# Step table of the stair passes stored as 16-bit (tile, bucket) pairs instead of packed 32-bit words

A Trainium2 kernel in raw Bass, reviewed for correctness before it was run.

## The reference

~~~python
import numpy as np
import jax
import jax.numpy as jnp
def _softmax(x, axis=-1):
    return jax.nn.softmax(x, axis=axis)
def _gelu(x):
    return jax.nn.gelu(x, approximate=True)
def _silu(x):
    return jax.nn.silu(x)
def _sigmoid(x):
    return jax.nn.sigmoid(x)
def _layernorm(x, axis=-1, eps=1e-05):
    m = jnp.mean(x, axis=axis, keepdims=True)
    v = jnp.var(x, axis=axis, keepdims=True)
    return (x - m) / jnp.sqrt(v + eps)
def _scatter_add(tgt, idx, src, axis=0):
    return tgt.at[idx].add(src)
def _segment_sum(src, seg, n):
    return jax.ops.segment_sum(src, seg, n)
kernel_name = 'mk_gnn_resnorm_d4_gnn_r32_1c2ccd'
def setup_inputs(seed: int=0):
    np.random.seed(seed)
    _w = jnp.asarray
    def _rec_inputs():
        import jax
        import jax.numpy as jnp
        _gk = jax.random.key(seed)
        x = -0.000202 + 1 * jax.random.normal(jax.random.fold_in(_gk, 1), (50000, 64), jnp.float32)
        src = jax.random.randint(jax.random.fold_in(_gk, 2), (50000,), 0, 50000, jnp.int32)
        dst = jnp.minimum((50000 * jax.random.uniform(jax.random.fold_in(_gk, 3), (50000,)) ** 2.0).astype(jnp.int32), 49999)
        _o = jnp.argsort(dst, stable=True)
        src = src[_o]
        dst = dst[_o]
        edge_type_8 = jax.random.randint(jax.random.fold_in(_gk, 13), (50000,), 0, 8, jnp.int32)
        edge_weight1 = jax.random.uniform(jax.random.fold_in(_gk, 14), (50000, 1), jnp.float32, 0.0, 0.999999)
        return (x, src, dst, edge_type_8, edge_weight1)
    x, src, dst, edge_type_8, edge_weight1 = _rec_inputs()
    def _L0_gnn_setup():
        import jax, jax.numpy as jnp
        import numpy as np
        N_NODES = 3125
        N_EDGES = 50000
        D_FEAT = 64
        key = jax.random.key(seed)
        k1, k2 = jax.random.split(key)
        x = jax.random.normal(k1, (N_NODES, D_FEAT), dtype=jnp.float32)
        edge_index = jax.random.randint(k2, (2, N_EDGES), 0, N_NODES, dtype=jnp.int64)
        return {'x': x, 'edge_index': edge_index}
    _L0_gnn_all = _L0_gnn_setup()
    _L0_gnn_in = {k: v for k, v in _L0_gnn_all.items() if k in ()}
    del _L0_gnn_all
    def _L1_gnn_setup():
        import jax, jax.numpy as jnp
        import numpy as np
        N_NODE = 50000
        N_EDGE = 31250
        IN_CH = 64
        HID_CH = 64
        NUM_REL = 8
        key = jax.random.key(seed)
        k1, k2, k3, k4 = jax.random.split(key, 4)
        x = jax.random.normal(k1, (N_NODE, IN_CH), dtype=jnp.float32)
        W = jax.random.normal(k2, (NUM_REL, IN_CH, HID_CH), dtype=jnp.float32)
        edge_index = jax.random.randint(k3, (2, N_EDGE), 0, N_NODE, dtype=jnp.int64)
        rel = jax.random.randint(k4, (N_EDGE,), 0, NUM_REL, dtype=jnp.int64)
        return {'x': x, 'W': W, 'edge_index': edge_index, 'rel': rel, 'num_node': N_NODE, 'num_edge': N_EDGE}
    _L1_gnn_all = _L1_gnn_setup()
    _L1_gnn_in = {k: v for k, v in _L1_gnn_all.items() if k in ('W',)}
    del _L1_gnn_all
    def _L2_gnn_setup():
        import jax, jax.numpy as jnp
        import numpy as np
        N_NODES = 50000
        N_EDGES = 25000
        NODE_NF = 64
        HIDDEN_NF = 128
        def _linear_params(key, fan_in, fan_out):
            kw, kb = jax.random.split(key)
            bound = 1.0 / np.sqrt(fan_in)
            W = jax.random.uniform(kw, (fan_in, fan_out), minval=-bound, maxval=bound, dtype=jnp.float32)
            b = jax.random.uniform(kb, (fan_out,), minval=-bound, maxval=bound, dtype=jnp.float32)
            return (W, b)
        key = jax.random.key(seed)
        ks = jax.random.split(key, 8)
        h = jax.random.normal(ks[0], (N_NODES, NODE_NF), dtype=jnp.float32)
        row = jax.random.randint(ks[1], (N_EDGES,), 0, N_NODES)
        col = jax.random.randint(ks[2], (N_EDGES,), 0, N_NODES)
        dist = jax.random.uniform(ks[3], (N_EDGES, 1), dtype=jnp.float32)
        eW1, eb1 = _linear_params(ks[4], 2 * NODE_NF + 1, HIDDEN_NF)
        eW2, eb2 = _linear_params(ks[5], HIDDEN_NF, HIDDEN_NF)
        nW1, nb1 = _linear_params(ks[6], HIDDEN_NF + NODE_NF, HIDDEN_NF)
        nW2, nb2 = _linear_params(ks[7], HIDDEN_NF, NODE_NF)
        return {'h': h, 'row': row, 'col': col, 'dist': dist, 'eW1': eW1, 'eb1': eb1, 'eW2': eW2, 'eb2': eb2, 'nW1': nW1, 'nb1': nb1, 'nW2': nW2, 'nb2': nb2}
    _L2_gnn_all = _L2_gnn_setup()
    _L2_gnn_in = {k: v for k, v in _L2_gnn_all.items() if k in ('eW1', 'eb1', 'eW2', 'eb2', 'nW1', 'nb1', 'nW2', 'nb2')}
    del _L2_gnn_all
    def _L3_gnn_setup():
        import jax, jax.numpy as jnp
        import numpy as np
        N = 3125
        E = 50000
        D = 64
        def _gcn_conv(x, src, dst, W, b, n):
            h = x @ W
            deg = jax.ops.segment_sum(jnp.ones(src.shape, x.dtype), dst, num_segments=n)
            dinv = jnp.where(deg > 0, jax.lax.rsqrt(deg), 0.0)
            norm = dinv[src] * dinv[dst]
            msg = h[src] * norm[:, None]
            return jax.ops.segment_sum(msg, dst, num_segments=n) + b
        key = jax.random.key(seed)
        ks = jax.random.split(key, 8)
        s = 1.0 / np.sqrt(D)
        return {'x': jax.random.normal(ks[0], (N, D), dtype=jnp.float32), 'edge_index': jax.random.randint(ks[1], (2, E), 0, N, dtype=jnp.int32), 'W1': jax.random.normal(ks[2], (D, D), dtype=jnp.float32) * s, 'b1': jnp.zeros((D,), dtype=jnp.float32), 'W2': jax.random.normal(ks[3], (D, D), dtype=jnp.float32) * s, 'b2': jnp.zeros((D,), dtype=jnp.float32), 'W_emb': jax.random.normal(ks[4], (D, D), dtype=jnp.float32) * s, 'b_emb': jnp.zeros((D,), dtype=jnp.float32)}
    _L3_gnn_all = _L3_gnn_setup()
    _L3_gnn_in = {k: v for k, v in _L3_gnn_all.items() if k in ('W1', 'b1', 'W2', 'b2', 'W_emb', 'b_emb')}
    del _L3_gnn_all
    return {'x': x, 'src': src, 'dst': dst, 'edge_type_8': edge_type_8, 'edge_weight1': edge_weight1, 'L1_gnn_W': _L1_gnn_in['W'], 'L2_gnn_eW1': _L2_gnn_in['eW1'], 'L2_gnn_eb1': _L2_gnn_in['eb1'], 'L2_gnn_eW2': _L2_gnn_in['eW2'], 'L2_gnn_eb2': _L2_gnn_in['eb2'], 'L2_gnn_nW1': _L2_gnn_in['nW1'], 'L2_gnn_nb1': _L2_gnn_in['nb1'], 'L2_gnn_nW2': _L2_gnn_in['nW2'], 'L2_gnn_nb2': _L2_gnn_in['nb2'], 'L3_gnn_W1': _L3_gnn_in['W1'], 'L3_gnn_b1': _L3_gnn_in['b1'], 'L3_gnn_W2': _L3_gnn_in['W2'], 'L3_gnn_b2': _L3_gnn_in['b2'], 'L3_gnn_W_emb': _L3_gnn_in['W_emb'], 'L3_gnn_b_emb': _L3_gnn_in['b_emb']}
def reference(x, src, dst, edge_type_8, edge_weight1, L1_gnn_W, L2_gnn_eW1, L2_gnn_eb1, L2_gnn_eW2, L2_gnn_eb2, L2_gnn_nW1, L2_gnn_nb1, L2_gnn_nW2, L2_gnn_nb2, L3_gnn_W1, L3_gnn_b1, L3_gnn_W2, L3_gnn_b2, L3_gnn_W_emb, L3_gnn_b_emb):
    import jax
    import jax.numpy as jnp
    def _L0_gnn_ref(x, edge_index):
        import jax, jax.numpy as jnp
        import numpy as np
        N_NODES = 3125
        N_EDGES = 50000
        D_FEAT = 64
        row, col = (edge_index[0], edge_index[1])
        n = x.shape[0]
        deg = jax.ops.segment_sum(jnp.ones(row.shape[0], dtype=x.dtype), row, num_segments=n)
        deg_inv_sqrt = jnp.where(deg > 0, jax.lax.rsqrt(jnp.maximum(deg, 1.0)) * jnp.where(deg > 0, 1.0, 0.0), 0.0)
        deg_inv_sqrt = jnp.where(deg > 0, jax.lax.rsqrt(jnp.maximum(deg, 1.0)), 0.0)
        norm = deg_inv_sqrt[row] * deg_inv_sqrt[col]
        msgs = x[col] * norm[:, None]
        out = jax.ops.segment_sum(msgs, row, num_segments=n)
        return out
    def _L1_gnn_ref(x, W, edge_index, rel, num_node, num_edge):
        import jax, jax.numpy as jnp
        import numpy as np
        N_NODE = 50000
        N_EDGE = 31250
        IN_CH = 64
        HID_CH = 64
        NUM_REL = 8
        src = edge_index[0, :num_edge]
        dst = edge_index[1, :num_edge]
        r = rel[:num_edge]
        xw = jnp.einsum('ni,rih->rnh', x, W)
        transformed = xw[r, src]
        out = jax.ops.segment_sum(transformed, dst, num_segments=num_node)
        return out
    def _L2_gnn_ref(h, row, col, dist, eW1, eb1, eW2, eb2, nW1, nb1, nW2, nb2):
        import jax, jax.numpy as jnp
        import numpy as np
        N_NODES = 50000
        N_EDGES = 25000
        NODE_NF = 64
        HIDDEN_NF = 128
        def _linear_params(key, fan_in, fan_out):
            kw, kb = jax.random.split(key)
            bound = 1.0 / np.sqrt(fan_in)
            W = jax.random.uniform(kw, (fan_in, fan_out), minval=-bound, maxval=bound, dtype=jnp.float32)
            b = jax.random.uniform(kb, (fan_out,), minval=-bound, maxval=bound, dtype=jnp.float32)
            return (W, b)
        edge_in = jnp.concatenate([h[row], h[col], dist], axis=1)
        e = jax.nn.silu(edge_in @ eW1 + eb1)
        e = jax.nn.silu(e @ eW2 + eb2)
        agg = jax.ops.segment_sum(e, row, num_segments=h.shape[0])
        node_in = jnp.concatenate([h, agg], axis=1)
        out = jax.nn.silu(node_in @ nW1 + nb1) @ nW2 + nb2
        return out
    def _L3_gnn_ref(x, edge_index, W1, b1, W2, b2, W_emb, b_emb):
        import jax, jax.numpy as jnp
        import numpy as np
        N = 3125
        E = 50000
        D = 64
        def _gcn_conv(x, src, dst, W, b, n):
            h = x @ W
            deg = jax.ops.segment_sum(jnp.ones(src.shape, x.dtype), dst, num_segments=n)
            dinv = jnp.where(deg > 0, jax.lax.rsqrt(deg), 0.0)
            norm = dinv[src] * dinv[dst]
            msg = h[src] * norm[:, None]
            return jax.ops.segment_sum(msg, dst, num_segments=n) + b
        n = x.shape[0]
        loop = jnp.arange(n, dtype=edge_index.dtype)
        src = jnp.concatenate([edge_index[0], loop])
        dst = jnp.concatenate([edge_index[1], loop])
        h = jax.nn.relu(_gcn_conv(x, src, dst, W1, b1, n))
        out = _gcn_conv(h, src, dst, W2, b2, n)
        return out + (x @ W_emb + b_emb)
    edge_index = jnp.stack([src, dst])
    x = _layernorm(x + _L0_gnn_ref(x, edge_index), axis=-1)
    x = _layernorm(x + _L1_gnn_ref(x, L1_gnn_W, edge_index, edge_type_8, 50000, 50000), axis=-1)
    x = _layernorm(x + _L2_gnn_ref(x, src, dst, edge_weight1, L2_gnn_eW1, L2_gnn_eb1, L2_gnn_eW2, L2_gnn_eb2, L2_gnn_nW1, L2_gnn_nb1, L2_gnn_nW2, L2_gnn_nb2), axis=-1)
    x = _layernorm(x + _L3_gnn_ref(x, edge_index, L3_gnn_W1, L3_gnn_b1, L3_gnn_W2, L3_gnn_b2, L3_gnn_W_emb, L3_gnn_b_emb), axis=-1)
    return x
_drawn_inputs = setup_inputs
def setup_inputs(seed=0):
    import zlib
    import numpy as np
    out = dict(_drawn_inputs(seed))
    spreads = {'L3_gnn_b1': (0.0, 0.1), 'L3_gnn_b2': (0.0, 0.1), 'L3_gnn_b_emb': (0.0, 0.1)}
    factors = {'edge_weight1': 8.0,
     'L2_gnn_eW1': 3.441,
     'L2_gnn_eb1': 8.0,
     'L2_gnn_eW2': 3.321,
     'L2_gnn_eb2': 8.0,
     'L2_gnn_nb1': 4.553}
    for name, (base, spread) in spreads.items():
        noise = np.random.default_rng([zlib.crc32(name.encode()), seed]).standard_normal(out[name].shape)
        drawn = base * np.exp(spread * noise) if base else spread * noise
        out[name] = jnp.asarray(drawn.astype(out[name].dtype))
    for name, factor in factors.items():
        out[name] = (out[name] * factor).astype(out[name].dtype)
    return out
~~~

## The kernel before

This version passed the check below.

Parts that the change does not touch are left out, as marked.

~~~python
import itertools
import numpy as np
import concourse.bass as bass
from concourse import mybir
from contextlib import ExitStack
F32 = mybir.dt.float32
F16 = mybir.dt.float16
BF16 = mybir.dt.bfloat16
I32 = mybir.dt.int32
U16 = mybir.dt.uint16
ALU = mybir.AluOpType
ACT = mybir.ActivationFunctionType
AX = mybir.AxisListType
P = 128
N = 50000
D = 64
HID = 128
REL = 8
QUAD = 4
QUADS = 98
ROUNDS = QUADS // 2
QE = QUAD * P
FULLQ = N // QE
RESTQ = N - FULLQ * QE
T = QUADS * QUAD
NR = P * T
PADKEY = NR - 1
CH = 28
CHUNKS = T // CH
CROUNDS = CHUNKS // 2
CW = CH * D
LASTP = P - 1
LASTT = N - LASTP * T
EPS = 1e-5
XPARTS = 8
XC = T // XPARTS
XW = XC * D
GS = 16
GROUPS = 49
STEPS = GS * GROUPS
BL = 8
BH = 49
BANKS = 49
RING = 4
SLOTS = 8
UNIT = 28
PARTS = 7
PARTT = T // PARTS
PART = T // QUAD
UQ = UNIT // QUAD
HELD = 128
BATCHES = T // SLOTS
HS = GS // 2
HOTS = 3
AHEAD = 64
XR = 8
XCHUNKS = 7
KS = STEPS // 7
WHELD = 64
WSLOTS = WHELD // SLOTS
# ... lines 61 to 78 left out
def prepare(nc, K, src, dst, rel, ew, x, xp):
    with ExitStack() as ctx:
        def sb(name, shape, dt=F32):
            return ctx.enter_context(nc.sbuf_tensor(f"pre_{name}", shape, dt))
        sems = []
        def sem(name):
            sems.append(ctx.enter_context(nc.semaphore(f"pre_{name}")))
# ... lines 86 to 94 left out
        p_t = [ctx.enter_context(nc.psum_tensor(f"pre_p_t{k}", [P, QUAD, P], F32)) for k in range(4)]
# ... lines 96 to 108 left out
        def _(pool):
# ... lines 110 to 119 left out
            nc.gpsimd.affine_select(out=K["after"][:, :], in_=K["after"][:, :],
                                    compare_op=ALU.is_gt, fill=0.0, base=0, pattern=[[1, P]],
                                    channel_multiplier=-1).then_inc(s_const, 1)
            nc.gpsimd.iota(iotai[:, :], [[1, STEPS]], base=0, channel_multiplier=0).then_inc(s_const, 1)
            nc.gpsimd.iota(slotsi[:, :], [[PART, QUAD]], base=0, channel_multiplier=1).then_inc(s_const, 1)
            nc.gpsimd.iota(bucketi[:, :], [[1, BL]], base=0, channel_multiplier=BL).then_inc(s_const, 1)
# ... lines 126 to 207 left out
class Sorter:
# ... lines 209 to 264 left out
    def step(self, dve, op):
        self.n += 1
        op.then_inc(self.sem("pre"), 1)
        dve.wait_ge(self.sem("pre"), self.n)
    def dve_digits(self, dve):
        nc = self.nc
        self.n = 0
        self.step(dve, nc.vector.tensor_copy(self.lowi[:, :], self.low))
        nc.vector.tensor_copy(self.low16[:, :], self.low).then_inc(self.sem("pre"), 1)
        nc.vector.tensor_scalar(self.bhi[:, :], self.lowi[:, :], 3, None, ALU.logical_shift_right
                                ).then_inc(self.sem("pre"), 1)
        self.n += 2
        self.step(dve, nc.vector.tensor_scalar(self.bli[:, :], self.lowi[:, :], BL - 1, None, ALU.bitwise_and))
        nc.vector.tensor_copy(self.bhb[:, :], self.bhi[:, :]).then_inc(self.sem("pre"), 1)
        self.n += 1
        self.step(dve, nc.vector.tensor_copy(self.blb[:, :], self.bli[:, :]))
# ... lines 281 to 320 left out
    def dve_starts(self, dve):
# ... lines 322 to 326 left out
        self.step(dve, nc.vector.tensor_tensor(self.starts[:, :], self.ends[:, :], self.total[:, :], ALU.subtract))
        nc.vector.tensor_copy(self.prior[:, 0, :], self.starts[:, :]).then_inc(self.sem("pre"), 1)
        self.n += 1
        for l in range(BL):
            nc.vector.tensor_tensor_scan(self.prior[:, 1:T, l], K["ones"][0:BH, 0:T - 1], self.counts[:, 0:T - 1, l],
                                         self.starts[:, l:l + 1], ALU.mult, ALU.add).then_inc(self.sem("pre"), 1)
        self.n += BL
        dve.wait_ge(self.sem("pre"), self.n)
    def dve_split(self, dve):
        nc, prior16 = self.nc, self.order["prior16"]
        self.step(dve, nc.vector.tensor_scalar(self.upper, self.prior[:, :, :], 8, None, ALU.logical_shift_right))
        self.step(dve, nc.vector.tensor_copy(prior16[:, :, 0, :], self.upper))
        self.step(dve, nc.vector.tensor_scalar(self.upper, self.prior[:, :, :], 255, None, ALU.bitwise_and))
        nc.vector.tensor_copy(prior16[:, :, 1, :], self.upper).then_inc(self.sem("prior"), 1)
    def dve_passed(self, dve):
# ... lines 342 to 346 left out
        nc.vector.tensor_scalar(self.groupi[:, 0:1], self.endi[:, BL - 1:BL], 4, None, ALU.logical_shift_right
                                ).then_inc(self.sem("pre"), 1)
        self.n += 1
        self.step(dve, nc.vector.tensor_scalar(self.groupi[:, 1:3], self.endi[:, BL // 2 - 1:BL:BL // 2], 3, None,
# ... lines 351 to 375 left out
    def dve_table(self, dve):
        nc, K, order = self.nc, self.K, self.order
        dve.wait_ge(self.sem("pgroup"), 1)
        nc.vector.tensor_copy(order["banks"][0:1, 0:BANKS], self.p_steps[0:1, 192:192 + BANKS])
        if "halves" in order:
            nc.vector.tensor_copy(order["half_banks"][0:1, :, :], self.p_steps[0:1, 256:384].rearrange(
# ... lines 382 to 387 left out
        for half in range(2):
            dve.wait_ge(self.sem("pj"), half + 1)
            part = slice(half * T, (half + 1) * T)
            self.step(dve, nc.vector.tensor_copy(order["keys"][:, part], self.p_j[half][:, 0:T]))
        steps_j = order["keys"]
        nc.vector.tensor_scalar(self.clipped[:, :], steps_j[0:1, :], float(T - 1), None, ALU.min
                                ).then_inc(self.sem("pre"), 1)
        self.n += 1
        self.step(dve, nc.vector.tensor_tensor(self.steps_i[:, :], K["iota"][0:1, :], steps_j[0:1, :], ALU.subtract))
        nc.vector.tensor_scalar(self.within[:, :], self.clipped[:, :], 4 * BL - 1, None, ALU.bitwise_and
                                ).then_inc(self.sem("pre"), 1)
        self.n += 1
        if "halves" in order:
            expand = order["expand"][:, :]
            self.step(dve, nc.vector.tensor_copy(expand, self.steps_i[:, :]))
            self.step(dve, nc.vector.tensor_scalar(expand, expand, RING * BL - 1, None, ALU.bitwise_and))
            nc.vector.tensor_scalar(expand, expand, 6, None, ALU.logical_shift_left).then_inc(self.sem("pre"), 1)
            self.n += 1
            buckets = order["table"][:, :]
            self.step(dve, nc.vector.tensor_scalar(buckets, self.clipped[:, :], 22, None, ALU.logical_shift_left))
            self.step(dve, nc.vector.tensor_tensor(expand, expand, buckets, ALU.bitwise_or))
            halves = order["halves"][0:1, :, :]
            half_i = self.steps_i[:, :].rearrange("p (g k) -> p g k", k=HS)
            half_c = self.clipped[:, :].rearrange("p (g k) -> p g k", k=HS)
            nc.vector.tensor_scalar(halves[:, :, 0:1], half_i[:, :, HS - 1:HS], 1.0, None, ALU.add)
            self.step(dve, nc.vector.tensor_scalar(self.clipped[:, :], self.clipped[:, :], 2, None,
                                                   ALU.logical_shift_right))
            nc.vector.tensor_scalar(halves[:, :, 1:2], half_c[:, :, HS - 1:HS], 1.0, None, ALU.add
                                    ).then_inc(self.sem("pre"), 1)
            self.n += 1
            dve.wait_ge(self.sem("pre"), self.n)
        self.step(dve, nc.vector.tensor_scalar(self.clipped[:, :], self.clipped[:, :], 1 if "halves" in order else 3,
                                               None, ALU.logical_shift_right))
        gates = order["gates"][0:1, :, :]
        rows_i = self.steps_i[:, :].rearrange("p (g k) -> p g k", k=GS)
        rows_c = self.clipped[:, :].rearrange("p (g k) -> p g k", k=GS)
        nc.vector.tensor_scalar(gates[:, :, 0:1], rows_i[:, :, GS - 1:GS], 1.0, None, ALU.add)
        nc.vector.tensor_scalar(gates[:, :, 1:2], rows_c[:, :, GS - 1:GS], 1.0, None, ALU.add)
        self.step(dve, nc.vector.tensor_copy(order["table"][:, :], self.steps_i[:, :]))
        self.step(dve, nc.vector.tensor_scalar(order["table"][:, :], order["table"][:, :], HELD - 1, None,
                                               ALU.bitwise_and))
        self.step(dve, nc.vector.tensor_scalar(order["table"][:, :], order["table"][:, :], 6, None,
                                               ALU.logical_shift_left))
        self.step(dve, nc.vector.tensor_scalar(self.within[:, :], self.within[:, :], 22, None,
                                               ALU.logical_shift_left))
        nc.vector.tensor_tensor(order["table"][:, :], self.within[:, :], order["table"][:, :], ALU.bitwise_or
                                ).then_inc(self.sem("steps"), 1)
    def dve_payload(self, dve):
        nc, K, place = self.nc, self.K, self.place
        other, third, extra = self.payload
        nc.vector.tensor_copy(place[:, :, 0], flat(K[other])).then_inc(self.sem("place"), 1)
        nc.vector.scalar_tensor_tensor(out=place[:, :, 1], in0=self.low, scalar=float(P), in1=self.high,
                                       op0=ALU.mult, op1=ALU.add).then_inc(self.sem("place"), 1)
        if third == "rel":
            nc.vector.scalar_tensor_tensor(out=place[:, :, 2], in0=flat(K["src"]), scalar=float(REL),
                                           in1=flat(K["rel"]), op0=ALU.mult, op1=ALU.add
                                           ).then_inc(self.sem("place"), 1)
        else:
            nc.vector.tensor_copy(place[:, :, 2], flat(K[third])).then_inc(self.sem("place"), 1)
        if extra is None:
            nc.vector.memset(place[:, :, 3], 0).then_inc(self.sem("place"), 1)
        else:
            nc.vector.tensor_copy(place.bitcast(F32)[:, :, 3], flat(K[extra])).then_inc(self.sem("place"), 1)
    def dve_rank(self, dve, q):
        h = q % 2
# ... lines 453 to 463 left out
    def dve_unit(self, dve, u):
# ... lines 465 to 480 left out
        dve.wait_ge(s_pos, m + 4)
        nc.vector.tensor_scalar(self.tile[:, :], self.posi[:, :], 7, None, ALU.logical_shift_right).then_inc(s_pos, 1)
        nc.vector.tensor_scalar(self.lane[:, :], self.posi[:, :], P - 1, None, ALU.bitwise_and).then_inc(s_pos, 1)
        dve.wait_ge(s_pos, m + 6)
        nc.vector.scalar_tensor_tensor(out=self.target[:, part], in0=self.lane[:, :], scalar=float(T),
                                       in1=self.tile[:, :], op0=ALU.mult, op1=ALU.add).then_inc(s_pos, 1)
        dve.wait_ge(s_pos, m + 7)
        nc.vector.sem_inc(s_pos, 1)
        nc.vector.sem_inc(self.sem("target"), 1)
    def pe_spread(self, pe, q):
        n = len(self.p_k)
# ... lines 492 to 504 left out
    def pe_lookup(self, pe, q):
# ... lines 506 to 510 left out
        for j in range(QUAD):
            t = q * QUAD + j
            at = (t % UNIT) * 2 * BL
            mm = self.nc.tensor.matmul(self.p_v[u % len(self.p_v)][:, at:at + 2 * BL], self.hott[h][:, j, :],
                                       self.order["prior16"][:, t, :, :].rearrange("p c l -> p (c l)"),
                                       start=True, stop=True)
# ... lines 517 to 533 left out
def order_sources(nc, K, sort, x, y):
    with ExitStack() as ctx:
        def sb(name, shape, dt=F32):
            return ctx.enter_context(nc.sbuf_tensor(f"s_{name}", shape, dt))
        def ps(name, shape):
            return ctx.enter_context(nc.psum_tensor(f"s_{name}", shape, F32))
        def sem(name):
            return sort.sem(name)
        HC = CH // 2
# ... lines 543 to 547 left out
        NX = 4
        LAG = 2
# ... lines 550 to 582 left out
        HCHUNKS = T // HC
# ... lines 584 to 736 left out
def stair_pass(nc, label, K, order, column, source, sums, fresh=None, sort=None, extra=None, turned=None,
               start=None, scale=None):
    with ExitStack() as ctx:
        def sb(name, shape, dt=F32):
            return ctx.enter_context(nc.sbuf_tensor(f"{label}_{name}", shape, dt))
        def ps(name, shape):
            return ctx.enter_context(nc.psum_tensor(f"{label}_{name}", shape, F32))
        sems = []
        def sem(name):
            sems.append(ctx.enter_context(nc.semaphore(f"stair_{name}")))
# ... lines 747 to 807 left out
        def _(pool):
            if fresh is not None:
                pool.wait_ge(s_index, 1)
            for i in range(T):
                if i >= HELD and i % SLOTS == 0:
                    pool.wait_ge(s_room, (i - HELD) // SLOTS + 1)
                if i >= SLOTS:
                    pool.wait_ge(s_land[i % SLOTS], before + 16 * (i // SLOTS))
# ... lines 816 to 820 left out
        def _(sp):
# ... lines 822 to 824 left out
            for b in range(BATCHES):
                if HELD // SLOTS <= b + 1 < BATCHES:
                    used = sp.value_load(order["used"][0:1, b + 1 - HELD // SLOTS:b + 2 - HELD // SLOTS],
                                         min_val=1, max_val=GROUPS)
                    sp.wait_ge(s_group, used)
                    sp.sem_inc(s_room, 1)
                for i in range(b * SLOTS, (b + 1) * SLOTS):
                    sp.wait_ge(s_land[i % SLOTS], before + 16 * (i // SLOTS + 1))
                    sp.sem_inc(s_ready, 1)
                if turned is not None and b == 12:
                    sp.wait_ge(s_keyt, 2)
# ... lines 836 to 839 left out
        def _(dve):
# ... lines 841 to 861 left out
            dve.wait_ge(s_nodes, 1)
            for g in range(GROUPS):
                if g >= 2:
                    dve.wait_ge(s_group, g - 1)
                nc.vector.tensor_tensor(hot[g % 2][:, :, :], bc(nodes[:, 0:P].unsqueeze(1), [P, GS, P]),
                                        bc(order["keys"][:, g * GS:(g + 1) * GS].unsqueeze(2), [P, GS, P]),
                                        ALU.is_equal).then_inc(s_hot, 1)
                tiles = dve.value_load(order["gates"][0:1, g, 0:1], min_val=1, max_val=T)
                banks = dve.value_load(order["gates"][0:1, g, 1:2], min_val=1, max_val=BANKS)
                dve.wait_ge(s_ready, tiles)
                dve.wait_ge(s_free, banks)
                dve.wait_ge(s_hot, g + 1)
                dve.sem_inc(s_go, 1)
                if extra is not None and g == 0:
                    dve.wait_ge(s_extrat, 1)
# ... lines 877 to 907 left out
        def _(pe):
# ... lines 909 to 916 left out
                    mm = flip128(nc, spare[0][0:PART, c * P:(c + 1) * P], code[:, c * PART:(c + 1) * PART],
                                 K["ident"][:, :])
                mm.then_inc(s_pcode, 1)
                pe.wait_ge(s_codet, 1)
                pe.wait_ge(s_chosen, QUAD)
                for half in range(2):
                    for c in range(QUAD):
                        mm = nc.tensor.matmul(spare[1 + half][:, 0:T], codet[:, c, :],
                                              chosen[:, c, half * T:(half + 1) * T], start=c == 0, stop=c == QUAD - 1)
                    mm.then_inc(s_pkeys, 1)
            if extra is not None:
                pe.wait_ge(s_list, 16)
                for c in range(QUAD):
                    mm = flip128(nc, spare[0][0:PART, c * P:(c + 1) * P],
                                 entry.bitcast(F32)[:, c * PART:(c + 1) * PART, 3], K["ident"][:, :])
                mm.then_inc(s_pextra, 1)
            for g in range(GROUPS):
                _, at = nc.values_load_multi_w_load_instructions(
                    order["table"][0:1, g * GS:(g + 1) * GS], [mybir.EngineType.PE], min_val=0,
                    max_val=((RING * BL - 1) * D << 16) + (HELD - 1) * D,
                    skip_runtime_bounds_check_because="both parts are masked to their rings before they are stored")
                pe.wait_ge(s_go, g + 1)
                for k in range(GS):
                    tile = nc.s_assert_within(
                        at[k] & 0xffff, 0, (HELD - 1) * D,
                        skip_runtime_bounds_check_because="the tile is masked to the ring before it is stored")
                    bucket = nc.s_assert_within(
                        at[k] >> 16, 0, (RING * BL - 1) * D,
                        skip_runtime_bounds_check_because="the bucket is masked to the ring before it is stored")
                    mm = nc.tensor.matmul(ring[:, bass.ds(bucket, D)], hot[g % 2][:, k, :],
                                          msgs[:, bass.ds(tile, D)], start=False, stop=False,
                                          skip_group_check=True)
                mm.then_inc(s_group, 1)
                if turned is not None and g == 1:
                    for half, (a, b) in enumerate(((0, 4), (4, 7))):
                        for k in range(a, b):
                            mm = flip128(nc, spare[1 + half][0:KS, (k - a) * P:(k - a + 1) * P],
                                         order["keys"][:, k * KS:(k + 1) * KS], K["ident"][:, :])
                        mm.then_inc(s_pkeyt, 1)
                if sort is not None:
                    if 4 <= g < 4 + 3 * PARTS and g % 3 == 1:
                        sort.pe_counts(pe, g // 3 - 1)
                    if g == 26:
                        sort.pe_base(pe)
                    if g == 33:
                        sort.pe_steps(pe)
        @block.scalar
        def _(act):
# ... lines 965 to 973 left out
            def bank_out(m):
# ... lines 975 to 978 left out
                for k in range(BL):
                    at = r * 512 + k * D
                    nc.scalar.activation(stage[r][:, k * D:(k + 1) * D], ring[:, at:at + D], ACT.Identity,
                                         scale=scale[:, m * BL + k:m * BL + k + 1]).then_inc(s_stage, 1)
            if start is None:
                act.wait_ge(s_blank, 1)
                act.sem_inc(s_free, RING)
            else:
                for b in range(RING):
# ... lines 988 to 1002 left out
            for m in range(BANKS):
                r = m % RING
                done = act.value_load(order["banks"][0:1, m:m + 1], min_val=1, max_val=GROUPS)
                act.wait_ge(s_group, done)
                if m >= RING:
# ... lines 1008 to 1027 left out
def mlp_pass(nc, K, order, source, expanded, keyrows, ews, messages, sums, weights):
    with ExitStack() as ctx:
        def sb(name, shape, dt=F32):
            return ctx.enter_context(nc.sbuf_tensor(f"m_{name}", shape, dt))
        def ps(name, shape):
            return ctx.enter_context(nc.psum_tensor(f"m_{name}", shape, F32))
        sems = []
        def sem(name):
            sems.append(ctx.enter_context(nc.semaphore(f"mlp_{name}")))
            return sems[-1]
        region = sb("region", [P, T * D])
        pairs = region[:, 0:XR * 1024]
        msgs = region[:, XR * 1024:XR * 1024 + WHELD * HID]
        far = sb("far", [P, AHEAD * D])
        keyrow = [sb(f"keyrow{r}", [P, GS * P], F16) for r in range(HOTS)]
        hot = [sb(f"hot{r}", [P, GS, P]) for r in range(HOTS)]
        later = XR * 1024 + WHELD * HID
        def piece(n):
            return region[:, later + n * QE:later + (n + 1) * QE]
# ... lines 1047 to 1050 left out
        ew = [region.bitcast(BF16)[0:9, 2 * (later + n * QE):2 * (later + n * QE) + QE] for n in range(8, 12)]
        table = region.bitcast(I32)[0:1, later + 12 * QE:later + 12 * QE + STEPS]
        stage = [sb(f"stage{r}", [P, 512]) for r in range(RING)]
        blank = sb("blank", [P, 512])
# ... lines 1055 to 1096 left out
        FARS = AHEAD // SLOTS
# ... lines 1098 to 1100 left out
        XPIECE = T * D // XCHUNKS
        @block.gpsimd
        def _(pool):
# ... lines 1104 to 1112 left out
            for b in range(BATCHES):
                pool.wait_ge(s_back[b % WSLOTS], 16 * (b // WSLOTS + 1))
                pool.sem_inc(s_ready, SLOTS)
        @block.sync
        def _(sp):
# ... lines 1118 to 1120 left out
            def hand_rows(c):
                sp.wait_ge(s_near[c % RING], 16 * (c // RING + 1))
                sp.sem_inc(s_held, XCHUNKS)
            def load_keys(g):
                if g >= HOTS:
                    sp.wait_ge(s_turned, g - HOTS + 1)
                sp.dma_start(keyrow[g % HOTS][:, :],
                             keyrows[g * GS:(g + 1) * GS, :].rearrange("s e -> (s e)").partition_broadcast(P)
                             ).then_inc(s_keyrow[g % HOTS], 16)
            def spill(c):
# ... lines 1131 to 1140 left out
            for c in range(XCHUNKS):
# ... lines 1142 to 1144 left out
                load_keys(c + 3)
            for g in range(XCHUNKS + 3, GROUPS):
                load_keys(g)
                while spills < (3 * g - 15) // 4:
# ... lines 1149 to 1152 left out
            def load_pair(c):
# ... lines 1154 to 1156 left out
                sp.wait_ge(s_spilled[c % FARS], 16 * (c // FARS + 1))
                sp.dma_start(pairs[:, r * 1024:(r + 1) * 1024].rearrange("p (t f) -> p t f", f=2 * D),
                             spread[:, c * SLOTS:(c + 1) * SLOTS, :]).then_inc(s_pair[r], 16)
            def load_weights(q):
# ... lines 1161 to 1187 left out
            for b in range(BATCHES):
                r = b % WSLOTS
                if b >= WSLOTS:
                    used = sp.value_load(order["used"][0:1, b - WSLOTS:b - WSLOTS + 1], min_val=1, max_val=GROUPS)
                    sp.wait_ge(s_half, used * 2)
                sp.dma_start(msgs[:, r * batch:(r + 1) * batch], kept[:, b * batch:(b + 1) * batch]
                             ).then_inc(s_back[r], 16)
        @block.vector
        def _(dve):
# ... lines 1197 to 1203 left out
                                        K["slots"][:, 0:1], None, ALU.is_equal).then_inc(s_turned, 1)
            turned(0)
            for g in range(GROUPS):
                if g + 1 < GROUPS:
                    turned(g + 1)
                tiles = dve.value_load(order["gates"][0:1, g, 0:1], min_val=1, max_val=T)
                banks = dve.value_load(order["gates"][0:1, g, 1:2], min_val=1, max_val=BANKS)
                dve.wait_ge(s_room, tiles)
                dve.wait_ge(s_held, banks)
                dve.wait_ge(s_turned, g + 1)
                dve.sem_inc(s_start, 1)
            for q in range(QUADS):
                dve.wait_ge(s_p2, q + 1)
                if q >= 2:
                    dve.wait_ge(s_e2, q - 1)
                nc.vector.tensor_tensor(biased[q % 2].rearrange("p (t f) -> p t f", f=HID), p_2[:, :, :],
                                        bc(weights["b2"][:, :].unsqueeze(1), [P, QUAD, HID]), ALU.add
                                        ).then_inc(s_b2, 1)
            nc.vector.tensor_scalar(table, order["table"][:, :], (WHELD - 1) << 6 | (RING * QUAD - 1) << 22, None,
                                    ALU.bitwise_and).then_inc(s_table, 1)
            dve.wait_ge(s_table, 1)
            nc.vector.tensor_scalar(table, table, 1, None, ALU.logical_shift_left).then_inc(s_table, 1)
            def one_hots(g):
                if g >= HOTS:
                    dve.wait_ge(s_half, 2 * (g - HOTS) + 2)
                nc.vector.tensor_tensor(hot[g % HOTS][:, :, :], bc(nodes[:, 0:P].unsqueeze(1), [P, GS, P]),
                                        bc(order["keys"][:, g * GS:(g + 1) * GS].unsqueeze(2), [P, GS, P]),
                                        ALU.is_equal).then_inc(s_hot, 1)
            one_hots(0)
            for g in range(GROUPS):
                if g + 1 < GROUPS:
                    one_hots(g + 1)
                for e in (2 * g, 2 * g + 1):
                    tiles = dve.value_load(order["halves"][0:1, e, 0:1], min_val=1, max_val=T)
                    banks = dve.value_load(order["halves"][0:1, e, 1:2], min_val=1, max_val=QUADS)
                    dve.wait_ge(s_ready, tiles)
                    dve.wait_ge(s_free, banks)
                    if e == 2 * g:
                        dve.wait_ge(s_hot, g + 1)
                    dve.sem_inc(s_go, 1)
        @block.tensor
        def _(pe):
            pe.wait_ge(s_blank, 1)
            for r in range(RING):
                nc.tensor.matmul(ring[:, r * 512:(r + 1) * 512], blank[:, 0:P], blank[:, :], start=True, stop=True)
            for g in range(GROUPS):
                _, at = nc.values_load_multi_w_load_instructions(
                    order["expand"][0:1, g * GS:(g + 1) * GS], [mybir.EngineType.PE], min_val=0,
                    max_val=((T - 1) * D << 16) + (RING * BL - 1) * D,
                    skip_runtime_bounds_check_because="the bucket is below T and the tile is masked to the ring")
                pe.wait_ge(s_start, g + 1)
                for k in range(GS):
                    tile = nc.s_assert_within(
                        at[k] & 0xffff, 0, (RING * BL - 1) * D,
                        skip_runtime_bounds_check_because="the tile is masked to the ring before it is stored")
                    bucket = nc.s_assert_within(
                        at[k] >> 16, 0, (T - 1) * D,
                        skip_runtime_bounds_check_because="the bucket is clipped to T - 1 before it is stored")
                    mm = nc.tensor.matmul(ring[:, bass.ds(tile, D)], hot[g % HOTS][:, k, :],
                                          region[:, bass.ds(bucket, D)], start=False, stop=False,
                                          skip_group_check=True)
                mm.then_inc(s_step, 1)
            def turn(q):
                pe.wait_ge(s_pair[q // 2 % XR], 16 * (q // 2 // XR + 1))
                if q >= 1:
                    pe.wait_ge(s_ht, q)
                at = q % (2 * XR) * QUAD * P
                for j in range(QUAD):
                    mm = flip128(nc, p_t[:, j * P:(j + 1) * P], pairs[:, at + j * P:at + (j + 1) * P], K["ident"][:, :])
                mm.then_inc(s_pt, 1)
            def first_product(q):
# ... lines 1275 to 1296 left out
            pe.wait_ge(s_table, 2)
            for g in range(GROUPS):
                _, at = nc.values_load_multi_w_load_instructions(
                    table[:, g * GS:(g + 1) * GS], [mybir.EngineType.PE], min_val=0,
                    max_val=((RING * QUAD - 1) * HID << 16) + (WHELD - 1) * HID,
                    skip_runtime_bounds_check_because="both parts are masked to their rings before they are stored")
                pe.wait_ge(s_go, 2 * g + 1)
                for k in range(GS):
                    if k == HS:
                        mm.then_inc(s_half, 1)
                        pe.wait_ge(s_go, 2 * g + 2)
                    tile = nc.s_assert_within(
                        at[k] & 0xffff, 0, (WHELD - 1) * HID,
                        skip_runtime_bounds_check_because="the tile is masked to the ring before it is stored")
                    bucket = nc.s_assert_within(
                        at[k] >> 16, 0, (RING * QUAD - 1) * HID,
                        skip_runtime_bounds_check_because="the bucket is masked to the ring before it is stored")
                    mm = nc.tensor.matmul(ring[:, bass.ds(bucket, HID)], hot[g % HOTS][:, k, :],
                                          msgs[:, bass.ds(tile, HID)], start=False, stop=False,
                                          skip_group_check=True)
                mm.then_inc(s_half, 1)
        @block.scalar
        def _(act):
            act.wait_ge(s_blank, 1)
            act.sem_inc(s_room, RING * BL)
            for b in range(BATCHES):
                r = b % RING
                done = act.value_load(order["used"][0:1, b:b + 1], min_val=1, max_val=GROUPS)
                act.wait_ge(s_step, done)
                if b >= RING:
# ... lines 1327 to 1372 left out
def place_and_relate(nc, K, sort, x, agg, x1, xw, wall):
    with ExitStack() as ctx:
        def sb(name, shape, dt=F32):
            return ctx.enter_context(nc.sbuf_tensor(f"d_{name}", shape, dt))
        def ps(name, shape):
            return ctx.enter_context(nc.psum_tensor(f"d_{name}", shape, F32))
        sems = []
        def sem(name):
            sems.append(ctx.enter_context(nc.semaphore(f"relate_{name}")))
            return sems[-1]
        WIDE = REL * D
# ... lines 1384 to 1401 left out
        NW = 4
# ... lines 1403 to 1427 left out
        SLOTS_ALL = CHUNKS * UQ
# ... lines 1429 to 1610 left out
def node_pass(nc, label, K, kind, ins, outs, weights=None, copy=None, turned=None):
# ... lines 1612 to 1614 left out
    NQ = CH // QUAD
    NS = 2 * NQ
    with ExitStack() as ctx:
        def sb(name, shape, dt=F32):
            return ctx.enter_context(nc.sbuf_tensor(f"{label}_{name}", shape, dt))
        def ps(name, shape):
            return ctx.enter_context(nc.psum_tensor(f"{label}_{name}", shape, F32))
        sems = []
        def sem(name):
            sems.append(ctx.enter_context(nc.semaphore(f"node_{name}")))
# ... lines 1625 to 1657 left out
        if dense:
# ... lines 1659 to 1664 left out
            XQ = QE if kind == "conv2" else QE // 2
# ... lines 1666 to 2024 left out
def gnn(nc, x, src, dst, rel, ew, W, eW1, eb1, eW2, eb2, nW1, nb1, nW2, nb2, W1, b1, W2, b2, We, be, out):
    def table(name, rows=NR, width=D):
        return nc.dram_tensor(name, [rows, width], F32, kind="Internal").ap()
# ... lines 2028 to 2037 left out
    listing = {n: nc.dram_tensor(f"list_{n}", [NR, 4], I32, kind="Internal").ap() for n in ("S", "D")}
# ... lines 2039 to 2042 left out
    ews = nc.dram_tensor("ew_by_source", [T, 9, P], BF16, kind="Internal").ap()
    keyrows = nc.dram_tensor("keys_by_step", [STEPS, P], F16, kind="Internal").ap()
# ... lines 2045 to 2047 left out
    with ExitStack() as ctx:
        def sb(name, shape, dt=F32):
            return ctx.enter_context(nc.sbuf_tensor(name, shape, dt))
        K = {name: sb(name, shape) for name, shape in (
            ("ident", [P, P]), ("before", [P, P]), ("after", [P, P]), ("iota", [P, STEPS]), ("slots", [P, QUAD]),
            ("bucket", [P, BL]), ("ones", [P, T]), ("eps", [P, 1]),
            ("dis", [P, T]), ("dinv", [P, T]), ("zero", [88, 2 * D]))}
        semaphores = {}
        def semaphore(name):
            if name not in semaphores:
                semaphores[name] = ctx.enter_context(nc.semaphore(name))
            return semaphores[name]
        K["semaphore"] = semaphore
        K["slots_dma"] = [semaphore(f"slot{r}") for r in range(SLOTS)]
        passes = itertools.count()
        K["landed"] = lambda: 16 * (T // SLOTS) * next(passes)
        K["iota16"] = sb("iota16", [P, T], F16)
        K["iotab"] = sb("iotab", [P, BH], BF16)
        K["ident16"] = sb("ident16", [P, P], F16)
        K["identb"] = sb("identb", [P, P], BF16)
        K["ones16"] = sb("ones16", [P, P], BF16)
        K["batch"] = sb("batch", [P, BATCHES])
        K["ending"] = sb("ending", [1, BATCHES])
        orders = {n: {"index": {c: sb(f"index_{n}{c}", [P, T], I32) for c in columns},
                      "used": sb(f"used_{n}", [1, 64], U16), "keys": sb(f"keys_{n}", [P, STEPS]),
                      "table": sb(f"table_{n}", [1, STEPS], I32), "gates": sb(f"gates_{n}", [1, GROUPS, 2], U16), "banks": sb(f"banks_{n}", [1, 64], U16)}
                  for n, columns in (("S", (0, 2)), ("D", (0, 2)))}
        orders["S"]["halves"] = sb("halves", [1, 2 * GROUPS, 2], U16)
        orders["S"]["half_banks"] = sb("half_banks", [1, BANKS, 2], U16)
        orders["S"]["expand"] = sb("expand", [1, STEPS], I32)
        wall = sb("wall", [P, REL * D])
        we1 = sb("we1", [P, HID])
        we1d = sb("we1d", [9, HID])
        we1d16 = sb("we1d16", [9, HID], BF16)
        we2 = sb("we2", [P, HID])
        be1 = sb("be1", [P, 1])
        be2 = sb("be2", [P, HID])
        wnx = sb("wnx", [P, 2, HID])
        wna = sb("wna", [HID, HID])
        wn2 = sb("wn2", [HID, D])
        bn1 = sb("bn1", [P, 1])
        w1 = sb("w1", [P, P])
        w2 = sb("w2", [P, P])
        wemb = sb("wemb", [P, P])
# ... lines 2092 to 2112 left out
        def sorted_by(name, shape, dt=F32):
            return sorting.enter_context(nc.sbuf_tensor(name, shape, dt))
# ... lines 2115 to 2136 left out
_INS = ["x", "src", "dst", "edge_type_8", "edge_weight1", "L1_gnn_W", "L2_gnn_eW1", "L2_gnn_eb1",
        "L2_gnn_eW2", "L2_gnn_eb2", "L2_gnn_nW1", "L2_gnn_nb1", "L2_gnn_nW2", "L2_gnn_nb2",
        "L3_gnn_W1", "L3_gnn_b1", "L3_gnn_W2", "L3_gnn_b2", "L3_gnn_W_emb", "L3_gnn_b_emb"]
def kernel(**inputs):
    import numpy as _np
    import concourse.bacc as _bacc
    from concourse import mybir as _mybir
    from concourse.bass_utils import run_bass_kernel_spmd as _run
    nc = _bacc.Bacc("TRN2", target_bir_lowering=False, num_devices=1)
    arrays, args = {}, []
    for name in _INS:
# ... lines 2148 to 2151 left out
        args.append(nc.dram_tensor(f"in_{name}", a.shape, _mybir.dt.from_np(a.dtype), kind="ExternalInput").ap())
    args.append(nc.dram_tensor("out_x", (N, D), F32, kind="ExternalOutput").ap())
# ... lines 2154 to 2157 left out
~~~

## The change

The PE loop of the stair passes used to load one packed 32-bit word per step and split it in registers with a mask and a shift. The change stores each step as two adjacent U16 values in `order["pairs"]`, so that PE loads the tile offset and the bucket offset ready to use and spends no register arithmetic on them. The byte layout equals the old word, so `mlp_pass` and the scratch use in `dve_table` keep working through an I32 view. `self.clipped`, no longer needed after the gates are taken, serves as scratch for the tile half.

~~~diff
--- before.py
+++ after.py
@@ -402,9 +402,9 @@
             self.step(dve, nc.vector.tensor_copy(expand, self.steps_i[:, :]))
             self.step(dve, nc.vector.tensor_scalar(expand, expand, RING * BL - 1, None, ALU.bitwise_and))
             nc.vector.tensor_scalar(expand, expand, 6, None, ALU.logical_shift_left).then_inc(self.sem("pre"), 1)
             self.n += 1
-            buckets = order["table"][:, :]
+            buckets = order["pairs"][0:1, :, :].rearrange("p s c -> p (s c)").bitcast(I32)
             self.step(dve, nc.vector.tensor_scalar(buckets, self.clipped[:, :], 22, None, ALU.logical_shift_left))
             self.step(dve, nc.vector.tensor_tensor(expand, expand, buckets, ALU.bitwise_or))
             halves = order["halves"][0:1, :, :]
             half_i = self.steps_i[:, :].rearrange("p (g k) -> p g k", k=HS)
@@ -422,17 +422,18 @@
         rows_i = self.steps_i[:, :].rearrange("p (g k) -> p g k", k=GS)
         rows_c = self.clipped[:, :].rearrange("p (g k) -> p g k", k=GS)
         nc.vector.tensor_scalar(gates[:, :, 0:1], rows_i[:, :, GS - 1:GS], 1.0, None, ALU.add)
         nc.vector.tensor_scalar(gates[:, :, 1:2], rows_c[:, :, GS - 1:GS], 1.0, None, ALU.add)
-        self.step(dve, nc.vector.tensor_copy(order["table"][:, :], self.steps_i[:, :]))
-        self.step(dve, nc.vector.tensor_scalar(order["table"][:, :], order["table"][:, :], HELD - 1, None,
-                                               ALU.bitwise_and))
-        self.step(dve, nc.vector.tensor_scalar(order["table"][:, :], order["table"][:, :], 6, None,
+        pairs, tile = order["pairs"][:, :, :], self.clipped
+        self.step(dve, nc.vector.tensor_copy(tile[:, :], self.steps_i[:, :]))
+        self.step(dve, nc.vector.tensor_scalar(tile[:, :], tile[:, :], HELD - 1, None, ALU.bitwise_and))
+        self.step(dve, nc.vector.tensor_scalar(tile[:, :], tile[:, :], 6, None, ALU.logical_shift_left))
+        nc.vector.tensor_copy(pairs[:, :, 0], tile[:, :]).then_inc(self.sem("pre"), 1)
+        self.n += 1
+        self.step(dve, nc.vector.tensor_scalar(self.within[:, :], self.within[:, :], 6, None,
                                                ALU.logical_shift_left))
-        self.step(dve, nc.vector.tensor_scalar(self.within[:, :], self.within[:, :], 22, None,
-                                               ALU.logical_shift_left))
-        nc.vector.tensor_tensor(order["table"][:, :], self.within[:, :], order["table"][:, :], ALU.bitwise_or
-                                ).then_inc(self.sem("steps"), 1)
+        self.step(dve, nc.vector.tensor_copy(pairs[:, :, 1], self.within[:, :]))
+        nc.vector.sem_inc(self.sem("steps"), 1)
     def dve_payload(self, dve):
         nc, K, place = self.nc, self.K, self.place
         other, third, extra = self.payload
         nc.vector.tensor_copy(place[:, :, 0], flat(K[other])).then_inc(self.sem("place"), 1)
@@ -931,18 +932,18 @@
                                  entry.bitcast(F32)[:, c * PART:(c + 1) * PART, 3], K["ident"][:, :])
                 mm.then_inc(s_pextra, 1)
             for g in range(GROUPS):
                 _, at = nc.values_load_multi_w_load_instructions(
-                    order["table"][0:1, g * GS:(g + 1) * GS], [mybir.EngineType.PE], min_val=0,
-                    max_val=((RING * BL - 1) * D << 16) + (HELD - 1) * D,
+                    order["pairs"][0:1, g * GS:(g + 1) * GS, :].rearrange("p s c -> p (s c)"), [mybir.EngineType.PE],
+                    min_val=0, max_val=(HELD - 1) * D,
                     skip_runtime_bounds_check_because="both parts are masked to their rings before they are stored")
                 pe.wait_ge(s_go, g + 1)
                 for k in range(GS):
                     tile = nc.s_assert_within(
-                        at[k] & 0xffff, 0, (HELD - 1) * D,
+                        at[2 * k], 0, (HELD - 1) * D,
                         skip_runtime_bounds_check_because="the tile is masked to the ring before it is stored")
                     bucket = nc.s_assert_within(
-                        at[k] >> 16, 0, (RING * BL - 1) * D,
+                        at[2 * k + 1], 0, (RING * BL - 1) * D,
                         skip_runtime_bounds_check_because="the bucket is masked to the ring before it is stored")
                     mm = nc.tensor.matmul(ring[:, bass.ds(bucket, D)], hot[g % 2][:, k, :],
                                           msgs[:, bass.ds(tile, D)], start=False, stop=False,
                                           skip_group_check=True)
@@ -1218,9 +1219,10 @@
                     dve.wait_ge(s_e2, q - 1)
                 nc.vector.tensor_tensor(biased[q % 2].rearrange("p (t f) -> p t f", f=HID), p_2[:, :, :],
                                         bc(weights["b2"][:, :].unsqueeze(1), [P, QUAD, HID]), ALU.add
                                         ).then_inc(s_b2, 1)
-            nc.vector.tensor_scalar(table, order["table"][:, :], (WHELD - 1) << 6 | (RING * QUAD - 1) << 22, None,
+            packed = order["pairs"][0:1, :, :].rearrange("p s c -> p (s c)").bitcast(I32)
+            nc.vector.tensor_scalar(table, packed, (WHELD - 1) << 6 | (RING * QUAD - 1) << 22, None,
                                     ALU.bitwise_and).then_inc(s_table, 1)
             dve.wait_ge(s_table, 1)
             nc.vector.tensor_scalar(table, table, 1, None, ALU.logical_shift_left).then_inc(s_table, 1)
             def one_hots(g):
@@ -2069,9 +2071,9 @@
         K["batch"] = sb("batch", [P, BATCHES])
         K["ending"] = sb("ending", [1, BATCHES])
         orders = {n: {"index": {c: sb(f"index_{n}{c}", [P, T], I32) for c in columns},
                       "used": sb(f"used_{n}", [1, 64], U16), "keys": sb(f"keys_{n}", [P, STEPS]),
-                      "table": sb(f"table_{n}", [1, STEPS], I32), "gates": sb(f"gates_{n}", [1, GROUPS, 2], U16), "banks": sb(f"banks_{n}", [1, 64], U16)}
+                      "pairs": sb(f"pairs_{n}", [1, STEPS, 2], U16), "gates": sb(f"gates_{n}", [1, GROUPS, 2], U16), "banks": sb(f"banks_{n}", [1, 64], U16)}
                   for n, columns in (("S", (0, 2)), ("D", (0, 2)))}
         orders["S"]["halves"] = sb("halves", [1, 2 * GROUPS, 2], U16)
         orders["S"]["half_banks"] = sb("half_banks", [1, BANKS, 2], U16)
         orders["S"]["expand"] = sb("expand", [1, STEPS], I32)
~~~

## The check

The check is the build for the chip, then a run in the instruction-level simulator with its race detector on. The run must end, and the outputs must be finite and agree with the reference within bounds. The ways it can end:

A. it passes
B. a data race: two accesses to the same memory (SBUF, PSUM or DRAM) that nothing orders, a PSUM bank conflict among them
C. a semaphore race: a wait that different increments can meet, or an increment or clear that is not ordered with a wait and can change what the wait sees
D. deadlock or hang: instructions wait on each other for ever, whether the build finds the cycle, the simulator stops, or the run times out
E. NaN or inf turns up in an output or on the way
F. wrong values: finite, but they differ from the reference by more than the check allows
G. a read of memory that was never written or still holds another tile's data, or an access out of bounds
H. the build refuses the kernel: no space, an operand or instruction that the hardware rules do not allow, or a check of the builder such as low-precision accumulation
I. the chip stops the program with an error

## The review, before the run

**Reuse of `self.clipped` (least trusted for ordering).** `gates[:, :, 1:2]` reads `rows_c`, a view of `self.clipped`, with no increment and no wait. The next write to that buffer is `nc.vector.tensor_copy(tile[:, :], self.steps_i[:, :])`. Before the change the copy went to `order["table"]`, so this write-after-read on the Vector engine is new.

The passing version already had the same hazard in the D order. There `self.within` is computed from the whole of `self.clipped` with only `self.n += 1`. With the `halves` branch skipped, the in-place shift of `self.clipped` follows at once. That overlap is larger than the strided 49-element read here and was accepted, and the engine is in order. The gate values are therefore taken before the overwrite.

**Read-after-write in the new chain.**
- The copy, mask and shift of `tile` each go through `self.step`, which waits for the full count.
- `pairs[:, :, 0]` reads the finished tile. Its increment is counted by `self.n += 1`, and the following `step` on `self.within` waits for both.
- `pairs[:, :, 1]` is copied only after that wait.

**Semaphores.** The new tail puts 6 increments on `pre` where there were 4, and `self.n` follows all of them. `steps` still gets exactly one increment. It is now a sequencer `sem_inc`, but it comes after a `step` has waited for the last copy, and the second copy's wait covers the first. `dve_unit` already uses this wait-then-`sem_inc` form.

**Scratch use of the buffer in S.** `buckets` is the I32 view of `pairs`. It is written under `step` and read into `expand` under `step`, so its reader has finished before the halves are stored. Both halves of all 784 steps are then written, so no byte is left over or unwritten.

**Layout and size.** `[1, STEPS, 2]` U16 is 784·4 = 3136 bytes, the same as the old I32 row. The low half is tile<<6 and the high half is within<<6. Read as a little-endian I32 this is `within << 22 | tile << 6`, the old word. The mask in `mlp_pass` therefore gives the same `table`. The bitcast acts on a contiguous row of 1568 elements and yields 784 words.

**Values.** The tile half is at most 127·64 = 8128 and the bucket half at most 31·64 = 1984. Both fit U16 and survive the converting copy exactly. `max_val=(HELD - 1) * D` is 8128 and covers both. The tighter bucket bound is restated by `s_assert_within`. The slices end at 8128+64 = 8192 and 1984+64 = 2048, which equal the extents `HELD * D` and `RING * 512`.

**Indices.** The slice `[0:1, g*GS:(g+1)*GS, :]` flattens to 32 values per group. `at[2 * k]` is the tile and `at[2 * k + 1]` the bucket, which matches the store order.

**Build (the other doubtful place).** The multi-value load now takes U16 and returns 32 values instead of 16. Single `value_load` calls already read U16 from `gates`, `used` and `banks`, so the element size is usable for register loads. PE holds 32 live values per group. The temporaries for `& 0xffff` and `>> 16` are gone, and every value dies before the next group's load. No shown line settles a per-call count limit or the register budget.

**Readers.** PE in the stair passes and DVE in `mlp_pass` only read `pairs`, under the same block structure as before. No use of the old key remains in the shown code. The matmul order, ring banks, gates and PSUM handling are untouched.

Chances: A 0.75, B 0.07, C 0.01, D 0.02, E 0.01, F 0.03, G 0.01, H 0.09, I 0.01

Forecast: A

## The result

The version failed with a data race.

~~~text
RaceCondition: Single-core race (core 0)
WRITE(s_clipped) without proper synchronization with prior op READ(s_clipped) which is DVE instruction #1401, but this WRITE is only synchronized with DVE instructions through #1399.
Prior Instruction I-3762 : DVE TensorScalarPtr out=[dt.uint16@gates_S_set+1:[[98, 1], [2, 49]]] in=[dt.int32@s_clipped_set+15:[[784, 1], [16, 49]], 1] op0=AluOpType.add reverse0=False op1=AluOpType.bypass reverse1=False apply_transpose=False is_tensor_scalar_addr=False is_scalar_tensor_tensor=False is_tensor_tensor_scan=False negate_second_output=False 
Current Instruction I-3763 : DVE TensorCopy out=[dt.int32@s_clipped_set:[[784, 1], [1, 784]]] in=[dt.float32@s_steps_i_set:[[784, 1], [1, 784]]]  update:S[order_pre]++1
~~~

## The repair

A later version passed the same check. Against the failing version:

~~~diff
--- before.py
+++ after.py
@@ -416,19 +416,19 @@
                                     ).then_inc(self.sem("pre"), 1)
             self.n += 1
             dve.wait_ge(self.sem("pre"), self.n)
         self.step(dve, nc.vector.tensor_scalar(self.clipped[:, :], self.clipped[:, :], 1 if "halves" in order else 3,
                                                None, ALU.logical_shift_right))
         gates = order["gates"][0:1, :, :]
         rows_i = self.steps_i[:, :].rearrange("p (g k) -> p g k", k=GS)
         rows_c = self.clipped[:, :].rearrange("p (g k) -> p g k", k=GS)
         nc.vector.tensor_scalar(gates[:, :, 0:1], rows_i[:, :, GS - 1:GS], 1.0, None, ALU.add)
-        nc.vector.tensor_scalar(gates[:, :, 1:2], rows_c[:, :, GS - 1:GS], 1.0, None, ALU.add)
+        self.step(dve, nc.vector.tensor_scalar(gates[:, :, 1:2], rows_c[:, :, GS - 1:GS], 1.0, None, ALU.add))
         pairs, tile = order["pairs"][:, :, :], self.clipped
         self.step(dve, nc.vector.tensor_copy(tile[:, :], self.steps_i[:, :]))
         self.step(dve, nc.vector.tensor_scalar(tile[:, :], tile[:, :], HELD - 1, None, ALU.bitwise_and))
         self.step(dve, nc.vector.tensor_scalar(tile[:, :], tile[:, :], 6, None, ALU.logical_shift_left))
         nc.vector.tensor_copy(pairs[:, :, 0], tile[:, :]).then_inc(self.sem("pre"), 1)
         self.n += 1
         self.step(dve, nc.vector.tensor_scalar(self.within[:, :], self.within[:, :], 6, None,
                                                ALU.logical_shift_left))
         self.step(dve, nc.vector.tensor_copy(pairs[:, :, 1], self.within[:, :]))
~~~

## Why

**The lines.** The fault is one unordered write after read on `self.clipped`. In code order in `dve_table`:

1. `self.step(...)` shifts `self.clipped` in place. `step` attaches an increment of `pre` and waits for it.
2. `nc.vector.tensor_scalar(gates[:, :, 0:1], rows_i[:, :, GS - 1:GS], 1.0, None, ALU.add)` reads `self.steps_i`. It has no increment.
3. `nc.vector.tensor_scalar(gates[:, :, 1:2], rows_c[:, :, GS - 1:GS], 1.0, None, ALU.add)` reads every sixteenth element of `self.clipped`. It has no increment and no wait stands between it and the next instruction.
4. `self.step(dve, nc.vector.tensor_copy(tile[:, :], self.steps_i[:, :]))` overwrites all of `self.clipped`, because `tile` is `self.clipped`. The wait inside `step` comes after the copy, so it does not hold the copy back.

**The message.** The prior instruction writes `gates_S_set+1:[[98, 1], [2, 49]]`, which is `gates[:, :, 1:2]`. It reads `s_clipped_set+15:[[784, 1], [16, 49]]`, which is `rows_c[:, :, GS - 1:GS]`: 49 elements, 16 apart, starting at 15. The current instruction writes all 784 elements of `s_clipped_set` from `s_steps_i_set` and carries `S[order_pre]++1`, so it is the copy under `step`. The read is DVE instruction #1401, and the write is ordered only through #1399. That fits the last wait being the one after the shift, with two unsignalled gate writes after it.

Before the change the copy went to `order["table"]`, and nothing shown after the gates in this function wrote `self.clipped`. The unsignalled read drew no report then. Turning `self.clipped` into scratch gave it a later writer.

**The repair.** The only changed line puts the second gate write under `self.step`. The read now increments `pre` on completion, and the engine waits for that count before the copy is issued. This is a real ordering and does not merely hide the report. `step` raises `self.n` together with the increment, so the later counts still match. The first gate write needs no wait of its own here, since it and the copy both only read `self.steps_i`.

**What has nothing to do with it.** The U16 layout, the I32 views in `dve_table` and `mlp_pass`, the 32-value load on PE and the final `sem_inc` on `steps` stand unchanged in the version that passed.

**What stays open.**
- The run stopped at the S order. Whether the D order would have been reported as well is not run. The repaired line is common to both.
- With the `halves` branch skipped, `self.within` is taken from the whole of `self.clipped`, and the in-place shift of `self.clipped` follows with no wait shown between them. The version before the change passed, and so did the repaired one. Nothing shown says why the detector accepts that pair and refuses this one. The pairs do differ: there the read is dense, matches the write and carries an increment of `pre` (though no wait), here it is strided against a dense write and carries no increment.

## On a chip

Harm on a chip is not shown. The Trainium skill's page "VectorE: DVE Perf Modes" measures stale results for a same-engine read after a write with no semaphore, and also says that an instruction that is not held can start before the earlier one has finished; it gives no measurement for a write after a read. If the copy did overtake the read, bank thresholds in `gates` could be taken from `self.steps_i` values, and the waits on `s_free` and `s_held` would use wrong counts.

## The review in hindsight

The review found the exact pair and called it "least trusted for ordering": the gate write reading `rows_c` "with no increment and no wait", then the copy into `tile`. It then chose A and gave B 0.07.

The step that went wrong is "That overlap is larger than the strided 49-element read here and was accepted, and the engine is in order." It assumed that one accepted pair in the D order licenses another write after read with no wait on this engine. It also assumed that a smaller overlap is a weaker case. Neither was checked, and the two pairs differ in access pattern and in that the read in the D order carries an increment while the gate read carries none.

A closer comparison stood a few lines above. In the `halves` branch, `halves[:, :, 1:2]` reads `half_c`, also a strided view of `self.clipped`, just before the same buffer is shifted in place. There the code has `.then_inc(self.sem("pre"), 1)`, `self.n += 1` and `dve.wait_ge(self.sem("pre"), self.n)`. The same shape of hazard is guarded there, and the new one has no guard.

The remaining checks (layout, values, counts on `pre`, the 32-value load) agree with the repaired version, which keeps all of those lines and passes.

## What to carry to other kernels

When a change turns a finished buffer into scratch, list its last readers and ask which wait each new write stands behind; a reader that was last before may carry no increment at all. A helper that waits after its own instruction orders what follows it; it does not order its own instruction after an unsignalled one in front of it. Program order on one engine did not satisfy the race detector here, and one accepted pair with no wait between did not show that another would be accepted.
